# A change to a kernel

A Trainium2 kernel in raw Bass. Each change is traced through the code before it is run; then its result is given, and at the end why.

## The inputs

From the reference program:

~~~python
kernel_name = 'mk_gnn_resnorm_d1_gnn_r32_89f8e5'
_drawn_inputs = setup_inputs
def setup_inputs(seed: int=0):
    np.random.seed(seed)
    _w = jnp.asarray
    def _rec_inputs():
        import jax
        import jax.numpy as jnp
        _gk = jax.random.key(seed)
        x = -0.0002117 + 1 * jax.random.normal(jax.random.fold_in(_gk, 1), (10000, 512), jnp.float32)
        src = jax.random.randint(jax.random.fold_in(_gk, 2), (10000,), 0, 10000, jnp.int32)
        dst = jnp.minimum((10000 * jax.random.uniform(jax.random.fold_in(_gk, 3), (10000,)) ** 2.0).astype(jnp.int32), 9999)
        _o = jnp.argsort(dst, stable=True)
        src = src[_o]
        dst = dst[_o]
        return (x, src, dst)
    x, src, dst = _rec_inputs()
    def _L0_gnn_setup():
        import jax, jax.numpy as jnp
        import numpy as np
        from functools import partial
        N_NODES = 50000
        N_EDGES = 5000
        D = 512
        N_LAYERS = 8
        LN_EPS = 1e-05
        def _layer_norm(x, g, b):
            mu = jnp.mean(x, axis=-1, keepdims=True)
            var = jnp.mean(jnp.square(x - mu), axis=-1, keepdims=True)
            return (x - mu) * jax.lax.rsqrt(var + LN_EPS) * g + b
        key = jax.random.key(seed)
        ks = jax.random.split(key, 4)
        features = jax.random.normal(ks[0], (N_NODES, D), dtype=jnp.float32)
        src = jax.random.randint(ks[1], (N_EDGES,), 0, N_NODES, dtype=jnp.int64)
        dst = jax.random.randint(ks[2], (N_EDGES,), 0, N_NODES, dtype=jnp.int64)
        Ws = jax.random.normal(ks[3], (N_LAYERS, D, D), dtype=jnp.float32) * (1.0 / np.sqrt(D))
        bs = jnp.zeros((N_LAYERS, D), dtype=jnp.float32)
        ln_g = jnp.ones((N_LAYERS, D), dtype=jnp.float32)
        ln_b = jnp.zeros((N_LAYERS, D), dtype=jnp.float32)
        return {'features': features, 'src': src, 'dst': dst, 'Ws': Ws, 'bs': bs, 'ln_g': ln_g, 'ln_b': ln_b}
    _L0_gnn_all = _L0_gnn_setup()
    _L0_gnn_in = {k: v for k, v in _L0_gnn_all.items() if k in ('Ws', 'bs', 'ln_g', 'ln_b')}
    del _L0_gnn_all
    return {'x': x, 'src': src, 'dst': dst, 'L0_gnn_Ws': _L0_gnn_in['Ws'], 'L0_gnn_bs': _L0_gnn_in['bs'], 'L0_gnn_ln_g': _L0_gnn_in['ln_g'], 'L0_gnn_ln_b': _L0_gnn_in['ln_b']}
def setup_inputs(seed=0):
    import zlib
    import numpy as np
    out = dict(_drawn_inputs(seed))
    spreads = {'L0_gnn_bs': (0.0, 0.1), 'L0_gnn_ln_g': (1.0, 0.2), 'L0_gnn_ln_b': (0.0, 0.1)}
    factors = {}
    for name, (base, spread) in spreads.items():
        noise = np.random.default_rng([zlib.crc32(name.encode()), seed]).standard_normal(out[name].shape)
        drawn = base * np.exp(spread * noise) if base else spread * noise
        out[name] = jnp.asarray(drawn.astype(out[name].dtype))
    for name, factor in factors.items():
        out[name] = (out[name] * factor).astype(out[name].dtype)
    return out
~~~

## The kernel

This version passes the check below.

~~~python
import concourse.bass as bass
from concourse import mybir
from contextlib import ExitStack
N = 10000
E = 10000
D = 512
LAYERS = 8
EPS = 1e-5
P = 128
KB = D // P
ET = P - 1
NE = 80
NR = 80
PADDED = NR * P
GS = 5
UN = 2 * GS
FS = 4
COLS = 8
C_LAST, C_MID, C_NIN, C_NINM, C_NOUT, C_ROW = range(6)
PRIME = 8
f32, f32r, i32, bf16 = mybir.dt.float32, mybir.dt.float32r, mybir.dt.int32, mybir.dt.bfloat16
ALU = mybir.AluOpType
ACT = mybir.ActivationFunctionType
def done(n):
    return n + PRIME
def build(nc, x, src, dst, Ws, bs, ln_g, ln_b, out):
    hbuf = nc.dram_tensor("h_rows", (PADDED, D), f32).ap()
    ntab_d = nc.dram_tensor("node_table", (PADDED, COLS), f32).ap()
    ctx = ExitStack()
    with ctx:
        def sb(n, s, d=f32):
            return ctx.enter_context(nc.sbuf_tensor(n, s, d))
        def sem(n):
            return ctx.enter_context(nc.semaphore(n))
        agg_t = sb("agg_t", [P, KB, PADDED])
        w_hi = sb("w_hi", [P, KB, D], f32r)
        w_lo = sb("w_lo", [P, KB, D], f32r)
        w_raw = sb("w_raw", [P, 2, D])
        b_rows = sb("b_rows", [2, D], f32r)
        zcol = sb("zcol", [P, KB])
        b_raw = w_raw
        bet = sb("bet", [P, D])
        s_hi = sb("s_hi", [P, 2, KB, P], f32r)
        s_lo = sb("s_lo", [P, 2, KB, P], f32r)
        b_high = s_hi[0:2, 0, :, :].rearrange("p a b -> p (a b)")
        rows = sb("rows", [P, GS, D])
        gam = rows[:, 4, :]
        sel = sb("sel", [P, 2, P])
        iota = sb("iota", [P, P])
        ones2 = sb("ones2", [2, P], f32r)
        negm = sb("negm", [2, 1])
        idx_now = sb("idx_now", [P, NE + GS], i32)
        idx_h = sb("idx_h", [P, NE + GS], i32)
        idx_f = sb("idx_f", [P, NR], i32)
        wgt_m = sb("wgt_m", [P, NE + 2])
        wgt_l = sb("wgt_l", [P, NE + 2])
        rel_m = sb("rel_m", [P, NE + 2])
        rel_l = sb("rel_l", [P, NE + 2])
        q0_m = sb("q0_m", [1, NE], i32)
        q0_l = sb("q0_l", [1, NE], i32)
        counts = sb("counts", [1, 2], i32)
        slot = sb("slot", [P, UN], i32)
        slot2 = sb("slot2", [P, 2 * FS], i32)
        stats = sb("stats", [P, FS, 6])
        mv = sb("mv", [P, FS, 2])
        var = sb("var", [P, FS])
        rstd = sb("rstd", [P, FS])
        mhalf = sb("mhalf", [P, 1])
        ps_a = [ctx.enter_context(nc.psum_tensor(f"ps_a{i}", [P, KB, P], f32)) for i in range(2)]
        ps_y = [ctx.enter_context(nc.psum_tensor(f"ps_y{i}", [P, D], f32)) for i in range(2)]
        ps_s = [ctx.enter_context(nc.psum_tensor(f"ps_s{i}", [P, D], f32)) for i in range(2)]
        class Space:
            at = 0
        def part(shape, d=f32):
            size = 1
            for v in shape[1:]:
                size *= v
            words = size * (2 if d is bf16 else 4) // 4
            flat = agg_t[:, :, :].rearrange("p k n -> p (k n)")[0:shape[0], Space.at:Space.at + words]
            Space.at += words
            if d is not f32:
                flat = flat.bitcast(d)
            if len(shape) == 3:
                flat = flat.rearrange("p (a b) -> p a b", b=shape[2])
            return flat
        src_i = part([P, NE], i32)
        dst_i = part([P, NE], i32)
        hilo_i = part([P, 4, NE], i32)
        hilo = part([P, 4, NE], bf16)
        iota_b = part([P, P], bf16)
        hot = [part([P, NE, n], bf16) for n in (NR, P, NR, P)]
        zero_bf = part([P, P], bf16)
        zero_row = part([P, D])
        node_i = part([NR, P], i32)
        iota_i = part([P, P], i32)
        valid = part([NR, P])
        outs, ins = part([NR, P]), part([NR, P])
        act_l, act_m = part([NR, P]), part([NR, P])
        row_sums = part([NR, 2])
        scan_l, scan_m = part([NR, P]), part([NR, P])
        before = part([NR, 2])
        totals = part([P, 2])
        ones_np = part([NR, P])
        lower = part([NR, NR])
        ntab = part([NR, P, COLS])
        t1, t2, t3 = part([NR, P]), part([NR, P]), part([NR, P])
        r1, r2 = part([NR, P]), part([NR, P])
        fidx = part([NR, P])
        ident = part([P, P])
        pick = part([P, P])
        dtab = part([P, NE, COLS])
        stab = part([P, NE, COLS])
        dslot = part([P, FS, COLS])
        sslot = part([P, FS, COLS])
        q0b = part([P, 2, NE])
        cnt_f, cnt_i, cnt_i2 = part([1, 2]), part([1, 2], i32), part([1, 2], i32)
        Space.at = 0
        xs = part([P, FS, D])
        hf = part([P, FS, D])
        of = part([P, FS, D])
        hot_ok = sem("one_hots_made")
        hist_ok = sem("histograms_done")
        deg_ok = sem("degrees_clipped")
        pow_ok = sem("norms_made")
        sums_ok = sem("row_sums_made")
        pre_ok = sem("prefix_done")
        fid_ok = sem("final_index_made")
        fidt_ok = sem("final_index_transposed")
        table_ok = sem("node_table_made")
        kept_ok = sem("all_table_rows_kept")
        pick_ok = sem("first_ranks_spread")
        v_step = sem("vector_steps")
        p_step = sem("pool_setup_steps")
        rows_clear = sem("zero_row_made")
        h_clear = sem("h_cleared")
        nt_st = sem("node_table_stored")
        tick = sem("pool_ticks")
        cp_idx = sem("index_copied")
        tg_d = [sem(f"dst_row_in{k}") for k in range(FS)]
        tg_s = [sem(f"src_row_in{k}") for k in range(FS)]
        tg_cp = sem("table_rows_kept")
        setup_ok = sem("setup_done")
        g_in = [sem(f"rows_gathered{k}") for k in range(GS)]
        sel_ok = sem("selection_made")
        ix_ok = sem("gather_indices_ready")
        now_ok = sem("indices_switched")
        agg_ok = sem("tile_summed")
        ev_ok = sem("sums_kept")
        edge_ok = sem("first_column_added")
        raw_in = [sem(f"w_chunk_in{k}") for k in range(2)]
        b_in = sem("bias_in")
        gb_in = sem("gamma_beta_in")
        w_ok = sem("w_chunk_split")
        b_ok = sem("bias_split")
        hi_ok = sem("high_half_made")
        lo_ok = sem("low_half_made")
        y_ok = sem("product_done")
        st_ok = sem("stats_made")
        act_tick = sem("act_ticks")
        dve_tick = sem("dve_ticks")
        mv_ok = sem("mean_var_made")
        var_ok = sem("var_eps_made")
        rs_ok = sem("rstd_made")
        t_ok = sem("centred")
        u_ok = sem("normalised")
        h_ok = sem("gelu_done")
        h_st = [sem(f"h_stored{k}") for k in range(2)]
        pe_tick = sem("pe_ticks")
        sp_tick = sem("sp_ticks")
        wh_ok = sem("w_high_made")
        bh_ok = sem("bias_high_made")
        v_tail = sem("tail_cleared")
        zero_ok = sem("column_cleared")
        xf_in = [sem(f"x_tile_in{k}") for k in range(FS)]
        hf_in = [sem(f"h_tile_in{k}") for k in range(FS)]
        f_sum = sem("residual_added")
        f_st = sem("final_stats")
        f_mv = sem("final_mean_var")
        f_ve = sem("final_var_eps")
        f_rs = sem("final_rstd")
        f_o = sem("final_rows_made")
        o_st = [sem(f"out_stored{k}") for k in range(FS)]
        o_last = sem("out_tail_stored")
        block = ctx.enter_context(nc.Block())
        def tile_counts(eng):
            eng.wait_ge(setup_ok, 1)
            mid = eng.value_load(counts[0:1, 0:1], min_val=2, max_val=NR // 2)
            last = eng.value_load(counts[0:1, 1:2], min_val=2, max_val=NR // 2)
            return mid, last, mid * 2, last * 2
        FULL = N // P
        TAIL = N - FULL * P
        FLOOP = FULL // FS * FS
        @block.sync
        def _(sp):
            sp.dma_start(src_i, src).then_inc(h_st[0], 16)
            sp.dma_start(dst_i, dst).then_inc(h_st[1], 16)
            sp.wait_ge(rows_clear, 1)
            sp.dma_start(hbuf.rearrange("(a p) n -> p a n", p=P),
                         zero_row.unsqueeze(1).to_broadcast([P, NR, D])).then_inc(h_clear, 16)
            sp.wait_ge(table_ok, 1)
            sp.dma_start(ntab_d.rearrange("(a b) c -> a b c", b=P), ntab).then_inc(nt_st, 16)
            sp.wait_ge(h_clear, 16)
            pairs_m, pairs_l, nbm, nbl = tile_counts(sp)
            def layer(L, pairs):
                base = L * nbm
                for q in range(KB):
                    sp.wait_ge(w_ok, done(L * KB + q - 1))
                    sp.sem_inc(sp_tick, 1)
                    if q == 0:
                        sp.wait_ge(b_ok, done(L))
                        sp.sem_inc(sp_tick, 1)
                    sp.dma_start(w_raw[:, q % 2, :], Ws[bass.ds(L, 1), q * P:(q + 1) * P, :]
                                 .rearrange("a p n -> p (a n)")).then_inc(raw_in[q % 2], 16)
                sp.wait_ge(w_ok, done(L * KB + KB))
                sp.sem_inc(sp_tick, 1)
                sp.dma_start(b_raw[0:2, 0, :], bs[bass.ds(L, 1), :].rearrange("a n -> (a n)")
                             .partition_broadcast(2)).then_inc(b_in, 16)
                sp.wait_ge(u_ok, done(base))
                sp.sem_inc(sp_tick, 1)
                sp.wait_ge(agg_ok, done(L * NE + NE))
                sp.sem_inc(sp_tick, 1)
                sp.dma_start(gam, ln_g[bass.ds(L, 1), :].rearrange("a n -> (a n)")
                             .partition_broadcast(P)).then_inc(gb_in, 16)
                sp.dma_start(bet[:, :], ln_b[bass.ds(L, 1), :].rearrange("a n -> (a n)")
                             .partition_broadcast(P)).then_inc(gb_in, 16)
                with sp.Fori(0, pairs) as pair:
                    c = pair * 2
                    for k in range(2):
                        j = base + c
                        sp.wait_ge(h_ok, done(j + k + 1))
                        sp.sem_inc(sp_tick, 1)
                        sp.dma_start(hbuf[bass.ds((c + k) * P, P), :], rows[:, 2 + k, :])\
                          .then_inc(h_st[k], 16)
            with sp.Fori(0, LAYERS - 1) as L:
                layer(L, pairs_m)
            layer(LAYERS - 1, pairs_l)
            sp.wait_ge(lo_ok, done((LAYERS - 1) * nbm + nbl))
            sp.sem_inc(sp_tick, 1)
            def load(t, k, n):
                if not isinstance(t, int):
                    sp.wait_ge(f_o, done(t + k - FS + 1))
                    sp.sem_inc(sp_tick, 1)
                sp.dma_start(xs[0:n, k, :], x[bass.ds((t + k) * P, n), :]).then_inc(xf_in[k], 16)
            def store(t, k, n):
                sp.wait_ge(f_o, done(t + k + 1))
                sp.sem_inc(sp_tick, 1)
                sp.dma_start(out[bass.ds((t + k) * P, n), :], of[0:n, k, :])\
                  .then_inc(o_st[k] if n == P else o_last, 16)
            for k in range(FS):
                load(0, k, P)
            with sp.Fori(0, (FLOOP - FS) // FS) as group:
                t = group * FS
                for k in range(FS):
                    store(t, k, P)
                    load(t + FS, k, P)
            for k in range(FS):
                store(FLOOP - FS, k, P)
                if FLOOP + k < FULL:
                    sp.dma_start(xs[:, k, :], x[(FLOOP + k) * P:(FLOOP + k + 1) * P, :]).then_inc(xf_in[k], 16)
                elif FLOOP + k == FULL:
                    sp.dma_start(xs[0:TAIL, k, :], x[FULL * P:N, :]).then_inc(xf_in[k], 16)
            for k in range(FULL - FLOOP):
                store(FLOOP, k, P)
            store(FLOOP, FULL - FLOOP, TAIL)
            for k in range(FS):
                sp.wait_ge(o_st[k], 16 * (FLOOP // FS + (FLOOP + k < FULL)))
            sp.wait_ge(o_last, 16)
        @block.gpsimd
        def _(pool):
            g = nc.gpsimd
            for s in (rs_ok, var_ok, cp_idx, lo_ok):
                pool.sem_inc(s, PRIME)
            g.memset(zero_row, 0.0).then_inc(rows_clear, 1)
            g.iota(node_i, pattern=[[1, P]], base=0, channel_multiplier=P).then_inc(p_step, 1)
            g.iota(iota_i, pattern=[[1, P]], base=0, channel_multiplier=0).then_inc(p_step, 1)
            g.memset(mhalf[:, :], -0.5).then_inc(p_step, 1)
            g.memset(ones_np, 1.0).then_inc(p_step, 1)
            g.memset(lower, 1.0).then_inc(p_step, 1)
            g.memset(ident, 0.0).then_inc(p_step, 1)
            g.memset(pick, 1.0).then_inc(p_step, 1)
            g.memset(negm[:, :], -1.0).then_inc(p_step, 1)
            pool.wait_ge(p_step, 8)
            g.affine_select(out=lower, in_=lower, compare_op=ALU.is_gt, fill=0.0, base=0,
                            pattern=[[1, NR]], channel_multiplier=-1).then_inc(p_step, 1)
            g.affine_select(out=ident, in_=ident, compare_op=ALU.not_equal, fill=1.0, base=0,
                            pattern=[[-1, P]], channel_multiplier=1).then_inc(p_step, 1)
            g.affine_select(out=pick, in_=pick, compare_op=ALU.is_equal, fill=0.0, base=-(ET - 1),
                            pattern=[[0, P]], channel_multiplier=1).then_inc(p_step, 1)
            g.affine_select(out=negm[:, :], in_=negm[:, :], compare_op=ALU.not_equal, fill=0.0, base=0,
                            pattern=[[0, 1]], channel_multiplier=1).then_inc(p_step, 1)
            pool.wait_ge(nt_st, 16)
            with pool.Fori(0, NE // (2 * FS)) as group:
                i = group * (2 * FS)
                for half in range(2):
                    own = slice(half * FS, half * FS + FS)
                    pool.wait_ge(tg_cp, done(2 * (i + (half - 1) * FS)))
                    pool.sem_inc(tick, 1)
                    g.tensor_copy(slot[:, own], dst_i[:, bass.ds(i + half * FS, FS)]).then_inc(cp_idx, 1)
                    g.tensor_copy(slot2[:, own], src_i[:, bass.ds(i + half * FS, FS)]).then_inc(cp_idx, 1)
                    pool.wait_ge(cp_idx, done(group * 4 + half * 2 + 2))
                    pool.sem_inc(tick, 1)
                    for k in range(FS):
                        n = half * FS + k
                        pool.wait_ge(tg_cp, done(2 * (i + n - FS + 1)))
                        pool.sem_inc(tick, 1)
                        g.indirect_dma_start(out=dslot[:, k, :], out_offset=None, in_=ntab_d[:, :],
                                             in_offset=bass.IndirectOffsetOnAxis(ap=slot[:, n:n + 1], axis=0))\
                         .then_inc(tg_d[k], 16)
                        g.indirect_dma_start(out=sslot[:, k, :], out_offset=None, in_=ntab_d[:, :],
                                             in_offset=bass.IndirectOffsetOnAxis(ap=slot2[:, n:n + 1], axis=0))\
                         .then_inc(tg_s[k], 16)
            pairs_m, pairs_l, nbm, nbl = tile_counts(pool)
            def sum_stage(L, table):
                with pool.Fori(0, NE // UN) as group:
                    i = L * NE + group * UN
                    for k in range(UN):
                        if k % GS == 0:
                            pool.wait_ge(ix_ok, L * (NE // GS + 1) + group * 2 + k // GS + 1)
                            pool.sem_inc(tick, 1)
                        pool.wait_ge(agg_ok, done(i + k - GS + 1))
                        pool.sem_inc(tick, 1)
                        g.indirect_dma_start(out=rows[:, k % GS, :], out_offset=None, in_=table[:, :],
                                             in_offset=bass.IndirectOffsetOnAxis(ap=slot[:, k:k + 1], axis=0))\
                         .then_inc(g_in[k % GS], 16)
            def low(j, c, k):
                pool.wait_ge(hi_ok, done(j + 1))
                pool.sem_inc(tick, 1)
                g.tensor_tensor(s_lo[:, k, :, :], agg_t[:, :, bass.ds(c * P, P)], s_hi[:, k, :, :].bitcast(f32),
                                ALU.subtract).then_inc(lo_ok, 1)
            def inverse(j, k):
                pool.wait_ge(mv_ok, done(j + 1))
                pool.sem_inc(tick, 1)
                g.tensor_scalar(var[:, k:k + 1], mv[:, k, 1:2], EPS, None, ALU.add).then_inc(var_ok, 1)
                pool.wait_ge(var_ok, done(j + 1))
                g.tensor_tensor(rstd[:, k:k + 1], var[:, k:k + 1], mhalf[:, :], ALU.pow).then_inc(rs_ok, 1)
            def w_stage(L, pairs):
                base, nb = L * nbm, pairs * 2
                low(base, 0, 0)
                with pool.Fori(0, pairs - 1) as pair:
                    c = pair * 2
                    for k in range(2):
                        low(base + c + k + 1, c + k + 1, 1 - k)
                        inverse(base + c + k, k)
                low(base + nb - 1, nb - 1, 1)
                inverse(base + nb - 2, 0)
                inverse(base + nb - 1, 1)
            def stored(n):
                for k in range(2):
                    pool.wait_ge(h_st[k], 16 + n * 8)
                    pool.sem_inc(tick, 1)
            sum_stage(0, x)
            w_stage(0, pairs_m)
            with pool.Fori(1, LAYERS - 1) as L:
                stored(L * nbm)
                sum_stage(L, hbuf)
                w_stage(L, pairs_m)
            stored((LAYERS - 1) * nbm)
            sum_stage(LAYERS - 1, hbuf)
            w_stage(LAYERS - 1, pairs_l)
            stored((LAYERS - 1) * nbm + nbl)
            IDX1 = 4 * NE // (2 * FS)
            def gather(t, k, n):
                if not isinstance(t, int) or t > 0:
                    pool.wait_ge(f_sum, done(t + k - FS + 1))
                    pool.sem_inc(tick, 1)
                g.tensor_copy(slot[:, k:k + 1], idx_f[:, bass.ds(t + k, 1)]).then_inc(cp_idx, 1)
                pool.wait_ge(cp_idx, done(IDX1 + t + k + 1))
                pool.sem_inc(tick, 1)
                g.indirect_dma_start(out=hf[0:n, k, :], out_offset=None, in_=hbuf[:, :],
                                     in_offset=bass.IndirectOffsetOnAxis(ap=slot[0:n, k:k + 1], axis=0))\
                 .then_inc(hf_in[k], 16)
            def rstd_of(t, k, n):
                pool.wait_ge(f_mv, done(t + k + 1))
                pool.sem_inc(tick, 1)
                g.tensor_scalar(var[0:n, k:k + 1], mv[0:n, k, 1:2], EPS, None, ALU.add).then_inc(f_ve, 1)
                pool.wait_ge(f_ve, done(t + k + 1))
                g.tensor_tensor(rstd[0:n, k:k + 1], var[0:n, k:k + 1], mhalf[0:n, :], ALU.pow).then_inc(f_rs, 1)
            for s in (f_ve, f_rs):
                pool.sem_inc(s, PRIME)
            for k in range(FS):
                gather(0, k, P)
            with pool.Fori(0, (FLOOP - FS) // FS) as group:
                t = group * FS
                for k in range(FS):
                    gather(t + FS, k, P)
                    rstd_of(t, k, P)
            for k in range(FS):
                if FLOOP + k <= FULL:
                    gather(FLOOP, k, P if FLOOP + k < FULL else TAIL)
                rstd_of(FLOOP - FS, k, P)
            for k in range(FULL - FLOOP):
                rstd_of(FLOOP, k, P)
            rstd_of(FLOOP, FULL - FLOOP, TAIL)
        @block.vector
        def _(dve):
            v = nc.vector
            for s in (tg_cp, w_ok, b_ok, mv_ok, t_ok, u_ok, edge_ok, st_ok, f_sum, f_st, f_mv, f_o):
                dve.sem_inc(s, PRIME)
            steps = [0]
            def link(ins, *also):
                steps[0] += 1
                ins.then_inc(v_step, 1)
                dve.wait_ge(v_step, steps[0])
            link(v.memset(zero_bf, 0.0))
            link(v.memset(ones2[:, :].bitcast(f32), 1.0))
            link(v.memset(ntab, 0.0))
            link(v.memset(q0b, 0.0))
            link(v.memset(zcol[:, :], 0.0))
            dve.wait_ge(h_st[0], 16)
            dve.wait_ge(h_st[1], 16)
            for n, e in enumerate((src_i, dst_i)):
                link(v.tensor_scalar(hilo_i[:, 2 * n, :], e, 7, None, ALU.logical_shift_right))
                link(v.tensor_scalar(hilo_i[:, 2 * n + 1, :], e, P - 1, None, ALU.bitwise_and))
            link(v.tensor_copy(hilo, hilo_i))
            link(v.memset(idx_now[:, NE:], 0.0))
            link(v.memset(idx_h[:, NE:], 0.0))
            link(v.tensor_scalar(idx_now[:, 0:NE], src_i, float(N - 1), None, ALU.min))
            dve.wait_ge(p_step, 12)
            link(v.tensor_copy(iota[:, :], iota_i))
            link(v.tensor_copy(iota_b, iota_i))
            for n, h in enumerate(hot):
                w = h.shape[2]
                v.tensor_tensor(h, iota_b[:, 0:w].unsqueeze(1).to_broadcast([P, NE, w]),
                                hilo[:, n, :].unsqueeze(2).to_broadcast([P, NE, w]), ALU.is_equal)\
                 .then_inc(hot_ok, 1)
            link(v.tensor_scalar(valid, node_i, float(N), None, ALU.is_lt))
            dve.wait_ge(hist_ok, 2)
            link(v.tensor_copy(outs, ps_s[0][0:NR, 0:P]))
            link(v.tensor_copy(ins, ps_s[1][0:NR, 0:P]))
            v.tensor_scalar(t1, outs, 1.0, None, ALU.max).then_inc(deg_ok, 1)
            v.tensor_scalar(t2, ins, 1.0, None, ALU.max).then_inc(deg_ok, 1)
            link(v.scalar_tensor_tensor(act_l, ins, 0.0, valid, ALU.is_gt, ALU.mult))
            link(v.scalar_tensor_tensor(act_m, outs, 0.0, act_l, ALU.is_gt, ALU.mult))
            link(v.tensor_tensor_scan(scan_l, ones_np, act_l, 0.0, ALU.mult, ALU.add))
            link(v.tensor_tensor_scan(scan_m, ones_np, act_m, 0.0, ALU.mult, ALU.add))
            v.tensor_copy(row_sums[:, 0:1], scan_l[:, P - 1:P]).then_inc(sums_ok, 1)
            v.tensor_copy(row_sums[:, 1:2], scan_m[:, P - 1:P]).then_inc(sums_ok, 1)
            dve.wait_ge(pre_ok, 2)
            link(v.tensor_copy(before, ps_s[0][0:NR, 0:2]))
            link(v.tensor_copy(totals, ps_s[1][:, 0:2]))
            c_last, c_mid = ntab[:, :, C_LAST], ntab[:, :, C_MID]
            link(v.scalar_tensor_tensor(c_last, scan_l, before[:, 0:1], act_l, ALU.add, ALU.subtract))
            link(v.scalar_tensor_tensor(c_mid, scan_m, before[:, 1:2], act_m, ALU.add, ALU.subtract))
            link(v.scalar_tensor_tensor(t3, c_mid, totals[0:NR, 1:2], act_l, ALU.subtract, ALU.mult))
            link(v.tensor_scalar(ntab[:, :, C_ROW], t3, totals[0:NR, 1:2], None, ALU.add))
            link(v.scalar_tensor_tensor(t3, c_last, totals[0:NR, 0:1], act_l, ALU.subtract, ALU.mult))
            v.tensor_scalar(fidx, t3, totals[0:NR, 0:1], None, ALU.add).then_inc(fid_ok, 1)
            dve.wait_ge(pow_ok, 2)
            for deg, root in ((t1, r1), (t2, r2)):
                link(v.reciprocal(root, root))
                link(v.tensor_tensor(deg, deg, root, ALU.mult))
                link(v.tensor_tensor(deg, deg, root, ALU.mult))
                link(v.tensor_scalar(deg, deg, -0.5, 1.5, ALU.mult, ALU.add))
            link(v.tensor_tensor(ntab[:, :, C_NOUT], t1, r1, ALU.mult))
            link(v.tensor_tensor(t2, t2, r2, ALU.mult))
            link(v.tensor_tensor(ntab[:, :, C_NIN], t2, valid, ALU.mult))
            link(v.tensor_tensor(ntab[:, :, C_NINM], t2, act_m, ALU.mult))
            v.engine_nop().then_inc(table_ok, 1)
            link(v.tensor_scalar(cnt_f, totals[0:1, :], float(2 * P), None, ALU.add))
            link(v.tensor_copy(cnt_i, cnt_f))
            link(v.tensor_scalar(cnt_i2, cnt_i, 8, None, ALU.logical_shift_right))
            link(v.tensor_scalar(counts[0:1, 0:1], cnt_i2[:, 1:2], 2.0, None, ALU.max))
            link(v.tensor_scalar(counts[0:1, 1:2], cnt_i2[:, 0:1], 2.0, None, ALU.max))
            dve.wait_ge(fidt_ok, 1)
            link(v.tensor_copy(idx_f[:, :], ps_s[0][:, 0:NR]))
            with dve.Fori(0, NE // FS) as group:
                i = group * FS
                for k in range(FS):
                    for got, one, kept in ((tg_d, dslot, dtab), (tg_s, sslot, stab)):
                        dve.wait_ge(got[k], i * 4 + 16)
                        dve.sem_inc(dve_tick, 1)
                        v.tensor_copy(kept[:, bass.ds(i + k, 1), :], one[:, k:k + 1, :]).then_inc(tg_cp, 1)
            dve.wait_ge(tg_cp, done(2 * NE))
            v.engine_nop().then_inc(kept_ok, 1)
            link(v.tensor_tensor(wgt_m[:, 0:NE], dtab[:, :, C_NINM], stab[:, :, C_NOUT], ALU.mult))
            link(v.tensor_tensor(wgt_l[:, 0:NE], dtab[:, :, C_NIN], stab[:, :, C_NOUT], ALU.mult))
            link(v.memset(wgt_m[:, NE:NE + 2], 0.0))
            link(v.memset(wgt_l[:, NE:NE + 2], 0.0))
            link(v.memset(rel_m[:, NE:NE + 2], 0.0))
            link(v.memset(rel_l[:, NE:NE + 2], 0.0))
            link(v.tensor_copy(idx_h[:, 0:NE], stab[:, :, C_ROW]))
            dve.wait_ge(pick_ok, 2)
            for n, (c, rel, q0) in enumerate(((C_MID, rel_m, q0_m), (C_LAST, rel_l, q0_l))):
                link(v.tensor_copy(q0b[:, n, 1:NE], ps_s[n][:, 0:NE - 1]))
                link(v.tensor_tensor(rel[:, 0:NE], dtab[:, :, c], q0b[:, n, :], ALU.subtract))
                link(v.tensor_copy(q0[:, :], q0b[0:1, n, :]))
            v.engine_nop().then_inc(setup_ok, 1)
            pairs_m, pairs_l, nbm, nbl = tile_counts(dve)
            SB = NE + 2
            def select(L, i, k, rel, wgt):
                v.tensor_scalar(sel[:, k % 2, :], iota[:, :], rel[:, bass.ds(i, 1)], wgt[:, bass.ds(i, 1)],
                                ALU.is_equal, ALU.mult).then_inc(sel_ok, 1)
            def indices(t, half):
                v.tensor_copy(slot[:, half * GS:half * GS + GS], idx_now[:, bass.ds(t, GS)]).then_inc(ix_ok, 1)
            def zero_tail(nb):
                v.tensor_copy(agg_t[:, :, bass.ds((nb - 2) * P, 2 * P)],
                              zcol[:, :].unsqueeze(2).to_broadcast([P, KB, 2 * P])).then_inc(v_tail, 1)
            def sum_stage(L, rel, wgt, q0):
                base = L * nbm
                dve.wait_ge(lo_ok, done(base))
                dve.sem_inc(dve_tick, 1)
                v.memset(agg_t[:, :, 0:1], 0.0).then_inc(zero_ok, 1)
                indices(0, 0)
                for k in range(2):
                    select(L, k, k, rel, wgt)
                for q in range(KB):
                    with dve.Fori(q * (NE // UN // KB), (q + 1) * (NE // UN // KB)) as group:
                        t = group * UN
                        i = L * NE + t
                        for k in range(UN):
                            r0 = dve.value_load(q0[0:1, bass.ds(t + k, 1)], min_val=0, max_val=N)
                            dve.wait_ge(ev_ok, done(i + k))
                            dve.wait_ge(edge_ok, done(i + k))
                            dve.sem_inc(dve_tick, 1)
                            dve.wait_ge(agg_ok, done(i + k + 1))
                            col = agg_t[:, :, bass.ds(r0, 1)]
                            v.tensor_tensor(col, ps_a[k % 2][:, :, 0:1], col, ALU.add).then_inc(edge_ok, 1)
                            select(L, t + k + 2, k, rel, wgt)
                            if k % GS == 0:
                                indices(t + k + GS, 1 - k // GS)
                    if q == 0:
                        dve.wait_ge(y_ok, done(base))
                        dve.sem_inc(dve_tick, 1)
                    dve.wait_ge(raw_in[q % 2], (L * 2 + q // 2 + 1) * 16)
                    dve.sem_inc(dve_tick, 1)
                    v.tensor_copy(w_hi[:, q, :], w_raw[:, q % 2, :]).then_inc(wh_ok, 1)
                    dve.wait_ge(wh_ok, L * KB + q + 1)
                    v.tensor_tensor(w_lo[:, q, :], w_raw[:, q % 2, :], w_hi[:, q, :].bitcast(f32), ALU.subtract)\
                     .then_inc(w_ok, 1)
                v.tensor_copy(idx_now[:, :], idx_h[:, :]).then_inc(now_ok, 1)
                dve.wait_ge(b_in, (L + 1) * 16)
                dve.sem_inc(dve_tick, 1)
                v.tensor_copy(b_high, b_raw[0:2, 0, :]).then_inc(bh_ok, 1)
                dve.wait_ge(bh_ok, L + 1)
                v.scalar_tensor_tensor(b_rows[:, :], b_high.bitcast(f32), negm[:, :], b_raw[0:2, 0, :],
                                       ALU.mult, ALU.add).then_inc(b_ok, 1)
            def norm(j, k):
                dve.wait_ge(y_ok, done(j + 1))
                v.bn_stats(stats[:, k, :], ps_y[k][:, :]).then_inc(st_ok, 1)
                dve.wait_ge(st_ok, done(j + 1))
                dve.sem_inc(dve_tick, 1)
                v.bn_aggr(mv[:, k, :], stats[:, k, :]).then_inc(mv_ok, 1)
                dve.wait_ge(h_ok, done(j - 1))
                dve.wait_ge(mv_ok, done(j + 1))
                dve.sem_inc(dve_tick, 1)
                v.scalar_tensor_tensor(rows[:, k, :], ps_y[k][:, :], mv[:, k, 0:1], gam,
                                       ALU.subtract, ALU.mult).then_inc(t_ok, 1)
                dve.wait_ge(t_ok, done(j + 1))
                dve.sem_inc(dve_tick, 1)
                dve.wait_ge(rs_ok, done(j + 1))
                v.scalar_tensor_tensor(rows[:, k, :], rows[:, k, :], rstd[:, k:k + 1], bet[:, :],
                                       ALU.mult, ALU.add).then_inc(u_ok, 1)
            def w_stage(L, pairs):
                base, nb = L * nbm, pairs * 2
                dve.wait_ge(gb_in, (L + 1) * 32)
                dve.sem_inc(dve_tick, 1)
                with dve.Fori(0, pairs) as pair:
                    for k in range(2):
                        norm(base + pair * 2 + k, k)
            zero_tail(nbm)
            with dve.Fori(0, LAYERS - 1) as L:
                sum_stage(L, rel_m, wgt_m, q0_m)
                w_stage(L, pairs_m)
            dve.wait_ge(lo_ok, done((LAYERS - 1) * nbm))
            dve.sem_inc(dve_tick, 1)
            zero_tail(nbl)
            sum_stage(LAYERS - 1, rel_l, wgt_l, q0_l)
            w_stage(LAYERS - 1, pairs_l)
            def add(t, k, n):
                for arrived in (xf_in, hf_in):
                    dve.wait_ge(arrived[k], t * (16 // FS) + 16)
                    dve.sem_inc(dve_tick, 1)
                v.tensor_tensor(xs[0:n, k, :], xs[0:n, k, :], hf[0:n, k, :], ALU.add).then_inc(f_sum, 1)
                dve.wait_ge(f_sum, done(t + k + 1))
                v.bn_stats(stats[0:n, k, :], xs[0:n, k, :]).then_inc(f_st, 1)
                dve.wait_ge(f_st, done(t + k + 1))
                dve.sem_inc(dve_tick, 1)
                v.bn_aggr(mv[0:n, k, :], stats[0:n, k, :]).then_inc(f_mv, 1)
            def result(t, k, n, first=False):
                dve.wait_ge(f_mv, done(t + k + 1))
                dve.sem_inc(dve_tick, 1)
                dve.wait_ge(f_rs, done(t + k + 1))
                dve.sem_inc(dve_tick, 1)
                if not first:
                    dve.wait_ge(o_st[k], t * (16 // FS))
                    dve.sem_inc(dve_tick, 1)
                v.tensor_scalar(of[0:n, k, :], xs[0:n, k, :], mv[0:n, k, 0:1], rstd[0:n, k:k + 1],
                                ALU.subtract, ALU.mult).then_inc(f_o, 1)
            add(0, 0, P)
            for k in range(FS):
                add((k + 1) // FS * FS, (k + 1) % FS, P)
                result(0, k, P, first=True)
            with dve.Fori(1, FLOOP // FS - 1) as group:
                t = group * FS
                for k in range(FS):
                    add(t + (k + 1) // FS * FS, (k + 1) % FS, P)
                    result(t, k, P)
            for n in range(FLOOP - FS, FULL + 1):
                k = n % FS
                if n < FULL:
                    add((n + 1) // FS * FS, (n + 1) % FS, P if n + 1 < FULL else TAIL)
                result(n - k, k, P if n < FULL else TAIL)
        @block.scalar
        def _(act):
            a = nc.scalar
            for s in (ev_ok, hi_ok, h_ok):
                act.sem_inc(s, PRIME)
            act.wait_ge(deg_ok, 2)
            a.activation(r1, t1, ACT.Sqrt).then_inc(pow_ok, 1)
            a.activation(r2, t2, ACT.Sqrt).then_inc(pow_ok, 1)
            act.preload_act_table(ACT.Gelu)
            pairs_m, pairs_l, nbm, nbl = tile_counts(act)
            def hold(s, n):
                act.wait_ge(s, n)
                act.sem_inc(act_tick, 1)
            def sum_stage(L, q0):
                hold(lo_ok, done(L * nbm))
                with act.Fori(0, NE // UN) as group:
                    t = group * UN
                    for k in range(UN):
                        i = L * NE + t
                        r0 = act.value_load(q0[0:1, bass.ds(t + k, 1)], min_val=0, max_val=N)
                        hold(agg_ok, done(i + k + 1))
                        hold(edge_ok, done(i + k + 1))
                        a.activation(agg_t[:, :, bass.ds(r0 + 1, P - 1)], ps_a[k % 2][:, :, 1:P], ACT.Copy)\
                         .then_inc(ev_ok, 1)
            def high(j, c, k):
                hold(y_ok, done(j - 1))
                a.activation(s_hi[:, k, :, :], agg_t[:, :, bass.ds(c * P, P)], ACT.Copy).then_inc(hi_ok, 1)
            def gelu(j, j_pair, k):
                hold(u_ok, done(j + 1))
                hold(h_st[k], j_pair * 8 + 16)
                a.activation(rows[:, 2 + k, :], rows[:, k, :], ACT.Gelu).then_inc(h_ok, 1)
            def w_stage(L, pairs):
                base, nb = L * nbm, pairs * 2
                hold(edge_ok, done(L * NE + NE))
                hold(ev_ok, done(L * NE + NE))
                hold(b_ok, done(L + 1))
                high(base, 0, 0)
                high(base + 1, 1, 1)
                with act.Fori(0, pairs - 1) as pair:
                    c = pair * 2
                    for k in range(2):
                        j = base + c
                        high(j + k + 2, c + k + 2, k)
                        gelu(j + k, j, k)
                for k in range(2):
                    gelu(base + nb - 2 + k, base + nb - 2, k)
            with act.Fori(0, LAYERS - 1) as L:
                sum_stage(L, q0_m)
                w_stage(L, pairs_m)
            sum_stage(LAYERS - 1, q0_l)
            w_stage(LAYERS - 1, pairs_l)
        @block.tensor
        def _(pe):
            mm = nc.tensor.matmul
            for s in (agg_ok, y_ok):
                pe.sem_inc(s, PRIME)
            for n in range(2):
                pe.wait_ge(hot_ok, 2 * n + 2)
                acc = ps_s[n][0:NR, 0:P]
                mm(acc, zero_bf[:, 0:NR], zero_bf, start=True, stop=False)
                with pe.Fori(0, NE // 16) as group:
                    for k in range(16):
                        i = group * 16 + k
                        mm(acc, hot[2 * n][:, bass.ds(i, 1), :].rearrange("p a b -> p (a b)"),
                           hot[2 * n + 1][:, bass.ds(i, 1), :].rearrange("p a b -> p (a b)"),
                           start=False, stop=False)
                mm(acc, zero_bf[:, 0:NR], zero_bf, start=False, stop=True).then_inc(hist_ok, 1)
            pe.wait_ge(sums_ok, 2)
            mm(ps_s[0][0:NR, 0:2], lower, row_sums, start=True, stop=True).then_inc(pre_ok, 1)
            mm(ps_s[1][:, 0:2], ones_np, row_sums, start=True, stop=True).then_inc(pre_ok, 1)
            pe.wait_ge(fid_ok, 1)
            nc.tensor.transpose(ps_s[0][:, 0:NR], fidx, ident[0:NR, 0:NR]).then_inc(fidt_ok, 1)
            pe.wait_ge(kept_ok, 1)
            mm(ps_s[0][:, 0:NE], pick, dtab[:, :, C_MID], start=True, stop=True).then_inc(pick_ok, 1)
            mm(ps_s[1][:, 0:NE], pick, dtab[:, :, C_LAST], start=True, stop=True).then_inc(pick_ok, 1)
            pairs_m, pairs_l, nbm, nbl = tile_counts(pe)
            def sum_stage(L):
                with pe.Fori(0, NE // UN) as group:
                    for k in range(UN):
                        i = L * NE + group * UN
                        pe.wait_ge(g_in[k % GS], (L * (NE // GS) + group * 2 + k // GS + 1) * 16)
                        pe.sem_inc(pe_tick, 1)
                        pe.wait_ge(sel_ok, i + L * 2 + k + 1)
                        pe.sem_inc(pe_tick, 1)
                        pe.wait_ge(ev_ok, done(i + k - 1))
                        pe.wait_ge(edge_ok, done(i + k - 1))
                        pe.sem_inc(pe_tick, 1)
                        for b in range(KB):
                            m = mm(ps_a[k % 2][:, b, :], rows[:, k % GS, b * P:(b + 1) * P], sel[:, k % 2, :],
                                   start=True, stop=True)
                        m.then_inc(agg_ok, 1)
            def w_stage(L, pairs):
                base, nb = L * nbm, pairs * 2
                pe.wait_ge(w_ok, done(L * KB + KB))
                pe.sem_inc(pe_tick, 1)
                pe.wait_ge(b_ok, done(L + 1))
                pe.sem_inc(pe_tick, 1)
                with pe.Fori(0, pairs) as pair:
                    c = pair * 2
                    for k in range(2):
                        j = base + c
                        pe.wait_ge(lo_ok, done(j + k + 1))
                        pe.sem_inc(pe_tick, 1)
                        pe.wait_ge(t_ok, done(j + k - 1))
                        pe.sem_inc(pe_tick, 1)
                        mm(ps_y[k][:, :], ones2[:, :], b_rows[:, :], start=True, stop=False)
                        for b in range(KB):
                            for s, w in ((s_hi, w_hi), (s_hi, w_lo), (s_lo, w_hi)):
                                last = s is s_lo and b == KB - 1
                                m = mm(ps_y[k][:, :], s[:, k, b, :], w[:, b, :], start=False, stop=last)
                        m.then_inc(y_ok, 1)
            with pe.Fori(0, LAYERS - 1) as L:
                sum_stage(L)
                w_stage(L, pairs_m)
            sum_stage(LAYERS - 1)
            w_stage(LAYERS - 1, pairs_l)
def kernel(x, src, dst, L0_gnn_Ws, L0_gnn_bs, L0_gnn_ln_g, L0_gnn_ln_b):
    import numpy as np
    import concourse.bacc as bacc
    from concourse.bass_utils import run_bass_kernel_spmd as run
    def tiles(e):
        flat = np.full(NE * ET, N, e.dtype)
        flat[:E] = e
        laid = np.full((P, NE), N, e.dtype)
        laid[:ET] = flat.reshape(NE, ET).T
        return laid
    arrays = {"in_x": np.ascontiguousarray(x), "in_src": tiles(np.asarray(src)), "in_dst": tiles(np.asarray(dst)),
              "in_Ws": np.ascontiguousarray(L0_gnn_Ws), "in_bs": np.ascontiguousarray(L0_gnn_bs),
              "in_ln_g": np.ascontiguousarray(L0_gnn_ln_g), "in_ln_b": np.ascontiguousarray(L0_gnn_ln_b)}
    nc = bacc.Bacc("TRN2", target_bir_lowering=False, num_devices=1)
    args = [nc.dram_tensor(k, v.shape, mybir.dt.from_np(v.dtype), kind="ExternalInput").ap()
            for k, v in arrays.items()]
    args.append(nc.dram_tensor("out_0", (N, D), f32, kind="ExternalOutput").ap())
    build(nc, *args)
    return run(nc, [arrays], core_ids=[0]).results[0]["out_0"]
~~~

## The check

Each version is built for the chip and then run in the instruction-level simulator with its race detector on. The run must end, and the outputs must be finite and agree with the reference within bounds. A version can fail by a data race, a semaphore race, a deadlock, NaN or inf, wrong values, a read of memory that it has not written, or a refusal by the build. The simulator fills memory that was never written with NaN and refuses most reads of bytes that still belong to an earlier tile.

## Change 1, to the kernel above

~~~diff
--- before.py
+++ after.py
@@ -336,12 +336,12 @@
             def w_stage(L, pairs):
                 base, nb = L * nbm, pairs * 2
                 low(base, 0, 0)
+                low(base + 1, 1, 1)
                 with pool.Fori(0, pairs - 1) as pair:
                     c = pair * 2
                     for k in range(2):
-                        low(base + c + k + 1, c + k + 1, 1 - k)
+                        low(base + c + k + 2, c + k + 2, k)
                         inverse(base + c + k, k)
-                low(base + nb - 1, nb - 1, 1)
                 inverse(base + nb - 2, 0)
                 inverse(base + nb - 1, 1)
             def stored(n):
@@ -359,38 +359,43 @@
             w_stage(LAYERS - 1, pairs_l)
             stored((LAYERS - 1) * nbm + nbl)
             IDX1 = 4 * NE // (2 * FS)
-            def gather(t, k, n):
+            def indices(t, half):
+                g.tensor_copy(slot2[:, half * FS:half * FS + FS], idx_f[:, bass.ds(t, FS)]).then_inc(cp_idx, 1)
+                pool.wait_ge(cp_idx, done(IDX1 + t // FS + 1) if isinstance(t, int) else done(IDX1 + 1) + t // FS)
+                pool.sem_inc(tick, 1)
+            def gather(t, k, n, half):
                 if not isinstance(t, int) or t > 0:
                     pool.wait_ge(f_sum, done(t + k - FS + 1))
                     pool.sem_inc(tick, 1)
-                g.tensor_copy(slot[:, k:k + 1], idx_f[:, bass.ds(t + k, 1)]).then_inc(cp_idx, 1)
-                pool.wait_ge(cp_idx, done(IDX1 + t + k + 1))
-                pool.sem_inc(tick, 1)
                 g.indirect_dma_start(out=hf[0:n, k, :], out_offset=None, in_=hbuf[:, :],
-                                     in_offset=bass.IndirectOffsetOnAxis(ap=slot[0:n, k:k + 1], axis=0))\
+                                     in_offset=bass.IndirectOffsetOnAxis(
+                                         ap=slot2[0:n, half * FS + k:half * FS + k + 1], axis=0))\
                  .then_inc(hf_in[k], 16)
             def rstd_of(t, k, n):
-                pool.wait_ge(f_mv, done(t + k + 1))
-                pool.sem_inc(tick, 1)
-                g.tensor_scalar(var[0:n, k:k + 1], mv[0:n, k, 1:2], EPS, None, ALU.add).then_inc(f_ve, 1)
                 pool.wait_ge(f_ve, done(t + k + 1))
                 g.tensor_tensor(rstd[0:n, k:k + 1], var[0:n, k:k + 1], mhalf[0:n, :], ALU.pow).then_inc(f_rs, 1)
-            for s in (f_ve, f_rs):
-                pool.sem_inc(s, PRIME)
+            pool.sem_inc(f_rs, PRIME)
+            indices(0, 0)
             for k in range(FS):
-                gather(0, k, P)
-            with pool.Fori(0, (FLOOP - FS) // FS) as group:
-                t = group * FS
+                gather(0, k, P, 0)
+            def group_of(t, half):
+                indices(t + FS, half)
                 for k in range(FS):
-                    gather(t + FS, k, P)
+                    gather(t + FS, k, P, half)
                     rstd_of(t, k, P)
+            LATER = FLOOP // FS - 2
+            group_of(0, 1)
+            with pool.Fori(0, LATER // 2) as group:
+                for half in range(2):
+                    group_of((group * 2 + half + 1) * FS, half)
+            group_of(LATER * FS, 0) if LATER % 2 else None
+            indices(FLOOP, 1)
             for k in range(FS):
                 if FLOOP + k <= FULL:
-                    gather(FLOOP, k, P if FLOOP + k < FULL else TAIL)
+                    gather(FLOOP, k, P if FLOOP + k < FULL else TAIL, 1)
                 rstd_of(FLOOP - FS, k, P)
-            for k in range(FULL - FLOOP):
-                rstd_of(FLOOP, k, P)
-            rstd_of(FLOOP, FULL - FLOOP, TAIL)
+            for k in range(FULL - FLOOP + 1):
+                rstd_of(FLOOP, k, P if FLOOP + k < FULL else TAIL)
         @block.vector
         def _(dve):
             v = nc.vector
@@ -503,21 +508,22 @@
                 indices(0, 0)
                 for k in range(2):
                     select(L, k, k, rel, wgt)
-                for q in range(KB):
-                    with dve.Fori(q * (NE // UN // KB), (q + 1) * (NE // UN // KB)) as group:
+                def tiles(first, end):
+                    with dve.Fori(first, end) as group:
                         t = group * UN
                         i = L * NE + t
                         for k in range(UN):
                             r0 = dve.value_load(q0[0:1, bass.ds(t + k, 1)], min_val=0, max_val=N)
-                            dve.wait_ge(ev_ok, done(i + k))
                             dve.wait_ge(edge_ok, done(i + k))
                             dve.sem_inc(dve_tick, 1)
-                            dve.wait_ge(agg_ok, done(i + k + 1))
+                            dve.wait_ge(ev_ok, done(i + k + 1))
                             col = agg_t[:, :, bass.ds(r0, 1)]
                             v.tensor_tensor(col, ps_a[k % 2][:, :, 0:1], col, ALU.add).then_inc(edge_ok, 1)
                             select(L, t + k + 2, k, rel, wgt)
                             if k % GS == 0:
                                 indices(t + k + GS, 1 - k // GS)
+                for q in range(KB):
+                    tiles(q, q + 1)
                     if q == 0:
                         dve.wait_ge(y_ok, done(base))
                         dve.sem_inc(dve_tick, 1)
@@ -527,14 +533,16 @@
                     dve.wait_ge(wh_ok, L * KB + q + 1)
                     v.tensor_tensor(w_lo[:, q, :], w_raw[:, q % 2, :], w_hi[:, q, :].bitcast(f32), ALU.subtract)\
                      .then_inc(w_ok, 1)
-                v.tensor_copy(idx_now[:, :], idx_h[:, :]).then_inc(now_ok, 1)
+                tiles(KB, KB + 1)
                 dve.wait_ge(b_in, (L + 1) * 16)
                 dve.sem_inc(dve_tick, 1)
                 v.tensor_copy(b_high, b_raw[0:2, 0, :]).then_inc(bh_ok, 1)
                 dve.wait_ge(bh_ok, L + 1)
                 v.scalar_tensor_tensor(b_rows[:, :], b_high.bitcast(f32), negm[:, :], b_raw[0:2, 0, :],
                                        ALU.mult, ALU.add).then_inc(b_ok, 1)
-            def norm(j, k):
+                tiles(KB + 1, NE // UN)
+                v.tensor_copy(idx_now[:, :], idx_h[:, :]).then_inc(now_ok, 1)
+            def centre(j, k):
                 dve.wait_ge(y_ok, done(j + 1))
                 v.bn_stats(stats[:, k, :], ps_y[k][:, :]).then_inc(st_ok, 1)
                 dve.wait_ge(st_ok, done(j + 1))
@@ -545,6 +553,7 @@
                 dve.sem_inc(dve_tick, 1)
                 v.scalar_tensor_tensor(rows[:, k, :], ps_y[k][:, :], mv[:, k, 0:1], gam,
                                        ALU.subtract, ALU.mult).then_inc(t_ok, 1)
+            def scale(j, k):
                 dve.wait_ge(t_ok, done(j + 1))
                 dve.sem_inc(dve_tick, 1)
                 dve.wait_ge(rs_ok, done(j + 1))
@@ -554,9 +563,15 @@
                 base, nb = L * nbm, pairs * 2
                 dve.wait_ge(gb_in, (L + 1) * 32)
                 dve.sem_inc(dve_tick, 1)
-                with dve.Fori(0, pairs) as pair:
+                centre(base, 0)
+                with dve.Fori(0, pairs - 1) as pair:
+                    j = base + pair * 2
                     for k in range(2):
-                        norm(base + pair * 2 + k, k)
+                        centre(j + k + 1, 1 - k)
+                        scale(j + k, k)
+                centre(base + nb - 1, 1)
+                scale(base + nb - 2, 0)
+                scale(base + nb - 1, 1)
             zero_tail(nbm)
             with dve.Fori(0, LAYERS - 1) as L:
                 sum_stage(L, rel_m, wgt_m, q0_m)
@@ -621,7 +636,6 @@
                         i = L * NE + t
                         r0 = act.value_load(q0[0:1, bass.ds(t + k, 1)], min_val=0, max_val=N)
                         hold(agg_ok, done(i + k + 1))
-                        hold(edge_ok, done(i + k + 1))
                         a.activation(agg_t[:, :, bass.ds(r0 + 1, P - 1)], ps_a[k % 2][:, :, 1:P], ACT.Copy)\
                          .then_inc(ev_ok, 1)
             def high(j, c, k):
@@ -651,6 +665,15 @@
                 w_stage(L, pairs_m)
             sum_stage(LAYERS - 1, q0_l)
             w_stage(LAYERS - 1, pairs_l)
+            act.sem_inc(f_ve, PRIME)
+            def add_eps(t, k, n):
+                hold(f_mv, done(t + k + 1))
+                a.activation(var[0:n, k:k + 1], mv[0:n, k, 1:2], ACT.Copy, bias=EPS).then_inc(f_ve, 1)
+            with act.Fori(0, FLOOP // FS) as group:
+                for k in range(FS):
+                    add_eps(group * FS, k, P)
+            for k in range(FULL - FLOOP + 1):
+                add_eps(FLOOP, k, P if FLOOP + k < FULL else TAIL)
         @block.tensor
         def _(pe):
             mm = nc.tensor.matmul
~~~

### Trace

1. Hunks in order.
- Pool `w_stage`: `low` now runs two tiles ahead of `inverse` (s_lo, s_hi, agg_t, lo_ok, hi_ok).
- Pool final part: indices copied four at a time into alternating halves of `slot2`. `rstd_of` loses the f_mv wait and the EPS add. The loop is unrolled by two halves.
- DVE `sum_stage`: `tiles(first, end)` replaces the inner loop. The column add waits ev_ok one higher and drops agg_ok. The bias split moves between groups 4 and 5, and the `idx_now` copy comes last.
- DVE `norm` is split into `centre` and `scale`, with `centre` one tile ahead.
- ACT `sum_stage` drops `hold(edge_ok, done(i + k + 1))`.
- ACT gains `add_eps` and the prime of f_ve.

2. Could low(j+2) overwrite s_lo[k] while PE still reads it for tile j? It waits hi_ok done(j+3), and `high(j+2)` held y_ok done(j+1), so product j has ended. The last loop trip does low(base+nb-1), so every tile is covered once and lo_ok still totals nb. For base+1, `high` held y_ok done(base), so s_lo[1] of the previous layer is free.

3. Can the deeper pipeline lock? From a layer start: high 0 and 1; low 0 and 1; PE y0 and y1 (t_ok done(0) is met). DVE runs centre 0 and centre 1, then scale 0, which needs rs_ok 1. Pool must first finish low 2, needing hi 3, needing y0: present. ACT then does gelu 0 after u 1, then high 3 with y_ok done(2). Pool low 3 and inverse 1 follow. DVE centre 2 needs y2 (lo 3, t_ok 1) and h_ok done(1), which is gelu 0. Scale 1 gets rs 2. Centre 3 needs y3 (lo 4, t 2) and gelu 1 (u 2). Each need is produced earlier, and a middle trip repeats this with larger j. At the end come centre(nb-1), scale(nb-2), scale(nb-1); Pool ends with two inverses and no `low`. It drains.

4. Buffers in that pipeline. bn_aggr of j+2 rewrites mv[k]: scale(j) precedes it on DVE and waited rs_ok done(j+1), so Pool has read mv. rstd[k] is rewritten after mv_ok of j+2, an increment behind scale(j) on the strict FIFO of DVE, with st_ok waited between. rows[k] is rewritten after h_ok done(j+1). ps_y[k] is rewritten after t_ok done(j+1). `scale` keeps its own t_ok wait for the same-engine read.

5. Sum stage counts. NE // UN = 8 groups: 0 to 3 with the weights, 4, then 5 to 7. All eight run once; select gives 82 per layer and ix_ok gives 17, matching the waits of PE and Pool.

6. PSUM bank of ps_a[k%2]: [P, 4, 128] fp32 is one bank. The old order was DVE then ACT; is there an order now? DVE waits `ev_ok, done(i + k + 1)`, so ACT's read of this tile ends first. ACT had held agg_ok, so the product is also complete and the dropped agg_ok wait is implied. PE reuses the bank only after ev_ok and edge_ok done(i+k-1), meaning tile i+k-2 is read by both. ACT on tile i+1 and DVE on tile i are in different banks. No collision.

7. Is agg_t safe without ACT's edge_ok wait? ACT of tile i+1 may run beside DVE's add of tile i. DVE touches column r_i; ACT writes r_{i+1}+1 to r_{i+1}+127. Edges are sorted by dst, C_MID and C_LAST are exclusive prefix ranks, and q0 is the rank of the previous tile's row ET-1, so r_{i+1} >= r_i. Even at r_{i+1} = r_i = 5, ACT starts at 6. Tile 0 has r=0 and tile 79 has the total; neither reverses the order. The byte sets in all four KB blocks are disjoint, although their strided spans interleave. ACT of i+2 cannot be that early: its product needs edge_ok of tile i.

8. The other direction: DVE of tile i+1 reads r_{i+1}, perhaps written by ACT of tile i; ev_ok done(i+2) covers it. A column equal to r_i needs DVE's own previous add; edge_ok done(i+k) covers it.

9. The removed hold also put ACT behind the zeroing. memset touches column 0 only, and ACT starts at 1. `zero_tail` touches the last two of at least four tiles. sel_ok, issued by DVE after it, gates agg_ok and therefore ACT. Closed through the FIFO.

10. Overwrites of sel and slot: select k replaces sel[k%2] after ev_ok of tile k, which follows agg_ok. The slot half rewritten at k=0 belonged to tiles already summed.

11. Bias split. s_hi[0:2, 0] is written after y_ok done(base) and lo_ok done(base), waited earlier; `high(base)` holds b_ok. SP loads b after w_ok KB, which precedes tiles(4,5). The next layer's w_raw load waits b_ok done(L). Good.

12. Final indices. cp_idx stands at 40 from setup. t=0 waits done(41); t=4 waits done(42); t=8 waits done(41)+2, its 43rd; t=72 is an int, done(59); t=76, done(60). Each is exact. Whether `t // FS` on a loop expression lowers is not shown; the int branch exists separately, so this is a small builder question.

13. Halves. Group 0 uses half 1, groups 1 to 16 alternate 0,1, group 17 (t=68) uses 0, and FLOOP=76 uses 1. LATER=17, so the odd case runs. indices(8,0) rewrites tile 0..3's half: gather(7) had waited f_sum done(4), so those gathers landed. The last copy reads idx_f[76:80] of 80. gather(76), (77) and (78, 16 rows) are issued. f_rs count: 4+64+4+4+3 = 79.

14. `add_eps`: 19*4+3 = 79 f_ve increments, all from ACT after its own prime. Is var[k] of tile n+4 written before Pool read tile n? f_mv of n+4 follows result(n), which waited f_rs done(n+1). mv[k] is likewise free of ACT's read because f_rs n came through f_ve n. First use against the layer's var: DVE waited rs_ok in `scale`. An immediate bias on an SBUF activation fits scale*in+bias, and copy is in every table set.

15. Lock in the final part? ACT reaches `add_eps` after the last gelu; Pool's `stored` needs only SP. DVE add(n+1) precedes result(n), and Pool's gather(n+4) needs f_sum n+1, which add(n) gives. It moves on.

16. Weighing: no fault found. The riskiest new access is ACT's write of r_{i+1}+1.. beside DVE's add at r_i, closed by the monotone q0 and by `bass.ds(r0 + 1, P - 1)`. Remaining doubts are a detector that takes whole spans, and the floor division of a loop expression. The forecast is a pass.

Verdict before the run: it passes the check (chance of passing: 77 in 100).

### Result

The version failed with a data race.

~~~text
RaceCondition: Single-core race (core 0)
WRITE(agg_t) without proper synchronization with prior op WRITE(agg_t) which is Activation instruction #3, but this WRITE is only synchronized with Activation instructions through #2.
Prior Instruction I-4959 : ACT Activation out=[dt.float32@agg_t_set:R[Activation_tmp_4957][[40960, 128], [10240, 4], [1, 127]]] in=[dt.float32@ps_a0_set+1:[[512, 128], [128, 4], [1, 127]], 0, 1, 0] func=ActivationFunctionType.Copy  update:S[sums_kept]++1
Current Instruction I-4985 : ACT Activation out=[dt.float32@agg_t_set:R[Activation_tmp_4983][[40960, 128], [10240, 4], [1, 127]]] in=[dt.float32@ps_a1_set+1:[[512, 128], [128, 4], [1, 127]], 0, 1, 0] func=ActivationFunctionType.Copy  update:S[sums_kept]++1
~~~

## Trying a fix

The message names two ACT writes of agg_t: I-4959 from ps_a0 and I-4985 from ps_a1. After the two Sqrt activations, instruction #3 is the write of tile 0; the write of tile 1 is ordered only through #2. Both cover 127 columns from r0 + 1, and these ranges overlap. `hold(agg_ok, done(i + k + 1))` brings only PE's `ev_ok, done(i + k - 1)`, the write two tiles back. The dropped `hold(edge_ok, done(i + k + 1))` had supplied the missing one, since the DVE add behind it waited `ev_ok, done(i + k)`. A repair must order each ACT write after the previous one. A hold of ACT on ev_ok does that and leaves the new freedom from DVE's add; an edge_ok hold would take it away.

~~~diff
--- before.py
+++ after.py
@@ -637,4 +637,5 @@
                         r0 = act.value_load(q0[0:1, bass.ds(t + k, 1)], min_val=0, max_val=N)
                         hold(agg_ok, done(i + k + 1))
+                        hold(ev_ok, done(i + k))
                         a.activation(agg_t[:, :, bass.ds(r0 + 1, P - 1)], ps_a[k % 2][:, :, 1:P], ACT.Copy)\
                          .then_inc(ev_ok, 1)
~~~

Before tile n, ACT has issued n writes, so `done(i + k)` is reachable at every tile and across layers, and cannot lock. It orders the overlapping writes. The remaining risk is ACT's write of tile n+1 beside DVE's add of tile n: the columns are disjoint, but their strided spans interleave, and this pair has not yet been tested. The final stage also stays unexercised. A pass is more likely than not. Chance of passing: 82 in 100.

The patched version passed the check.

The run confirms that the added `hold(ev_ok, done(i + k))` cures the fault, and that the detector accepts ACT's write beside DVE's add in interleaved columns; the patched version was not run on a chip. Nothing of the change is given up except ACT writes in flight together. The cause states as fact that "instruction #3 is the write of tile 0"; that number rests on counting the two Sqrt activations, so it is likely. No run tested another hunk alone.

## Why change 1 failed

The rule comes from the message: an ACT write to `agg_t` must be synchronized, by a wait or an explicit drain, behind an earlier overlapping ACT write. The order matters, since the later tile must win in the shared columns. Whether a chip is harmed stays unclear: the Trainium skill's PSUM page calls the ScalarE queue strict FIFO, and its ScalarE page says back-to-back ACTIVATEs overlap by about 93 ns.

The trace in hindsight. Step 7 went wrong. It asked "Is agg_t safe without ACT's edge_ok wait?" and compared only ACT of tile i+1 with DVE of tile i. Steps 8 and 9 added DVE after ACT and the zeroing. No step set ACT of tile i+1 against ACT of tile i, although step 7's own case, r = 5 for both, makes both write columns 6 to 132.

Step 6 already held the needed number: PE waits for ev_ok done(i+k-1), one short of the previous tile. Asking what the removed hold carried through DVE's old `dve.wait_ge(ev_ok, done(i + k))` would have shown the lost completion.

Step 16 found no fault because, for `agg_t`, it weighed the ACT and DVE pair only. Its doubt about a detector that takes whole spans is settled by the patched version, which passed with that pair still unordered. The counts in steps 5, 12, 13 and 14 recount correctly.

To carry over. When a cross-engine wait is removed, list what it carried transitively, including completion of the same engine's previous write, and check overlapping consecutive writes of that engine for a remaining wait or explicit drain.
